# Two-layer graph attention over a binary adjacency, with row normalisation

A Trainium2 kernel in raw Bass, and a series of changes to it. Each change is traced through the code, then its result is given.

Each layer handles the 4096 rows in eight supertiles of 512, with eight steps `k` per supertile. GpSimd loads adjacency blocks and forms most weighted values in `split`, VectorE splits them into bf16 parts and makes the 0/1 masks, ScalarE does the compares, exponentials and part copies, and the tensor engine multiplies masks by weights into the `acc` banks. An epilogue shared by VectorE, GpSimd and ScalarE divides and normalises the finished rows, and the tensor engine turns and projects layer-0 rows into layer-1 values through the PSUM buffer `pg`. In the first supertile `pg` also carries the projected score pieces and the turned `wl1`. All order between engines comes from counting semaphores such as `s_set`, `grp_set`, `w_prod`, `w_vec`, `w_act` and `adj_landed`.

## The inputs

The reference program's inputs, by name, type and shape:

~~~text
x: float32 [4096, 64]
adj: int32 [4096, 4096]
L0_gnn_a: float32 [128, 1]
L1_gnn_W: float32 [64, 64]
L1_gnn_a: float32 [128, 1]
~~~

## The kernel

This version passes the check below. Parts that the changes do not touch are left out, as marked.

~~~python
from contextlib import ExitStack
import concourse.bass as bass
from concourse import mybir
P = 128
N = 4096
F = 64
NQ = 8
TI = 4
KB = 8
NB = 4
ROWS = TI * P
KP = 2
NU = KB // KP
UW = KP * P
FD = F + 1
PD = F + 2
SPLIT = 3
WC = SPLIT * FD
SR = 8
MR = 4
SLOPE = (0.01, 0.2)
EPS = 1e-5
BELOW, ABOVE = -40.0, 20.0
LEAST = 1e-30
WORD = 0xFFFFFFFF
NOT_BINARY = 0xC3C3C3C3
NARROW = 0xC4C4C4C4
BIT = (0x20202020, 0x04040404)
WEAKER = 2.0 ** 7
EPI = (13, 17)
CENTRES = 1
LEAD = 2
LOOKS = (3, 5, 6)
LATE_LOOKS = (2, 4, 5, 6, 3)
FEWER = 4
WEIGH = 2
XP = 4
LATE = 5
MEAN_STEPS = (4, 5, 6, 7)
LOTS = ((0, 1), (1, 2), (2, 4))
AT_W, AT_A, AT_D = 0, 128, 256
SUMS = 0
ALU = mybir.AluOpType
ACT = mybir.ActivationFunctionType
AX = mybir.AxisListType
F32 = mybir.dt.float32
BF16 = mybir.dt.bfloat16
FP8 = mybir.dt.float8e4
E5M2 = mybir.dt.float8e5
I32 = mybir.dt.int32
U32 = mybir.dt.uint32
U16 = mybir.dt.uint16
U8 = mybir.dt.uint8
I8 = mybir.dt.int8
def fast_attention(nc, x, adj, a0, w1, a1, x1_dram, out, flag, stored):
    with ExitStack() as ctx:
        def sb(name, shape, dt):
            return ctx.enter_context(nc.sbuf_tensor(name, shape, dt))
        def ps(name, shape, dt):
            return ctx.enter_context(nc.psum_tensor(name, shape, dt))
        def sem(name):
            return ctx.enter_context(nc.semaphore(name))
# ... lines 63 to 69 left out
        vsum = sb("vsum", [P, 2, F], F32)
        val = sb("val", [P, KB * NB, FD], F32)
        split = sb("split", [P, 2, NB, 2, 2, FD], F32)
        x_chunks = sb("x_chunks", [P, NQ * TI, F], F32)
# ... lines 74 to 101 left out
        def spare(q):
            return mask_t[:, q, :, :].rearrange("p u i -> p (u i)").bitcast(F32).rearrange("p (t d) -> p t d", d=F)
# ... lines 104 to 196 left out
        def parts_of(i):
            return split[:, is_odd(i)]
        def weights_of(layer, i):
            return wmov[:, layer].rearrange("p (g b) c -> p g b c", b=NB)[:, i]
        def top_of(i):
            return parts_of(i).rearrange("p b s r c -> p (b s r c)").bitcast(BF16)\
                .rearrange("p (b s r c h) -> p b s r c h", b=NB, s=2, r=2, h=2)[:, :, :, :, :, 1]
# ... lines 204 to 215 left out
        def stat_bank(layer):
            return pg[:, :] if layer else srcb[:, 1, :]
        def by_group(cols):
            return cols[:, :].rearrange("p (g b) -> p g b", b=NB)
        def wide(col, c):
            return col.unsqueeze(2).broadcast_to([P, TI, c])
        def later(count):
            return not isinstance(count, int) or count > 0
        def apart(eng, count):
            if not isinstance(count, int):
                eng.nop(nofuse=True)
        def is_first(q):
            return isinstance(q, int) and q == 0
        def is_second(q):
            return isinstance(q, int) and q == 1
        def is_third(q):
            return isinstance(q, int) and q == 2
        def is_last(q):
            return isinstance(q, int) and q == NQ - 1
        def is_odd(q):
            return int(q % 2)
        def all_supertiles(eng, body):
            for layer in range(2):
                body(layer, 0)
                body(layer, 1)
                body(layer, 2)
                with eng.Fori(0, (NQ - 4) // 2) as i:
                    body(layer, 2 * i + 3)
                    body(layer, 2 * i + 4)
                body(layer, NQ - 1)
        def pairs(q, m):
            return NU * (q - 1) + m + 1
        def pieces(q, m):
            return KB + pairs(q, m)
        def next_pair(q, m):
            return (q, m + 1) if m < NU - 1 else (q + 1, 0)
        def pair_ahead(layer, q, k):
            if layer == 1 or k % KP or is_last(q) and k == KB - KP or is_first(q) and k < KB - KP:
                return None
            return next_pair(q, k // KP)
        def mask_at(block):
            return block // KP, block % KP
        def is_weak(g):
            return mask_at(g)[1] == 1
        def lot_of(g):
            return [NB * g < piece * h1 for h0, h1 in LOTS].index(True)
        def b_lots(layer, g):
            if layer == 0:
                return 3 * lot_of(g) + (3 if is_weak(g) else 2)
            return 3 * len(LOTS) + 2 * (g + 1)
        def s_lots(layer, q):
            return 4 if layer else 2
        def before(layer, q):
            if is_first(q):
                return None if layer == 0 else (0, NQ - 1, NQ - 1)
            return layer, q - 1, NQ * layer + q - 1
        def multiply(eng, ops, layer, i):
            n = NQ * layer + i
            g = i
            cs = slice(NB * g, NB * g + NB)
            if layer == 1:
                eng.wait_ge(grp_set, 3 * (g + 1))
            elif i:
                eng.wait_ge(poss, max(i - 1, 1))
            eng.wait_ge(b_set, b_lots(layer, g))
            if n > 1:
                eng.wait_ge(w_vec, WEIGH * (n - 1))
                if layer == 1 and i - 2 >= LATE:
                    eng.wait_ge(w_pool, i - 1 - LATE)
                else:
                    eng.wait_ge(w_act, n - 1)
            ops.tensor_tensor(parts_of(i)[:, :, :, 0, :], val[:, cs, :].unsqueeze(2).broadcast_to([P, NB, 2, FD]),
                              bcol[:, :, cs].rearrange("p s b -> p b s").unsqueeze(3).broadcast_to([P, NB, 2, FD]),
                              ALU.mult).then_inc(w_prod, 1)
        def epilogue_sums(eng, ops, layer, q, Q):
            done, base = pdone[layer], EPI[layer] * q
            numf, tmpf = num[:, :, 0:F], tmp[:, :, 0:F]
            if layer == 1 and is_first(q):
                eng.wait_ge(pdone[0], EPI[0] * NQ)
            elif later(q):
                eng.wait_ge(done, base)
            eng.wait_ge(acc_free, TI * (Q + 1))
            eng.wait_ge(a_set, s_lots(layer, q))
            ops.tensor_tensor(num, part[:, :, 0, :], wide(acol[:, layer, 0, q, :], FD), ALU.mult)\
                .then_inc(done, 1)
            ops.tensor_tensor(tmp, part[:, :, 1, :], wide(acol[:, layer, 1, q, :], FD), ALU.mult)\
                .then_inc(done, 1)
            eng.wait_ge(done, base + 2)
# ... lines 304 to 364 left out
        def _(sp):
# ... lines 366 to 368 left out
            for s in range(2):
                for i in range(2):
                    sp.dma_start(ablk[i * F:(i + 1) * F, 2 * s + i:2 * s + i + 1], a0[s * F:(s + 1) * F, :])\
                        .then_inc(ablk_landed, 16)
            for i in range(2):
                sp.dma_start(wl1[i * F:(i + 1) * F, :], w1).then_inc(w_landed, 16)
# ... lines 375 to 385 left out
            def body(layer, q):
                if before(layer, q) is not None:
                    store(*before(layer, q)[0:2])
                if layer == 1:
                    load_resid(q)
# ... lines 391 to 394 left out
        def _(pool):
            nc.gpsimd.memset(ident[:, :], 0.0).then_inc(ident_zero, 1)
            nc.gpsimd.memset(odd[:, :], 0).then_inc(looked, 1)
            nc.gpsimd.memset(ones[:, :], 1.0).then_inc(ones_set, 1)
            nc.gpsimd.memset(ablk[:, :], 0.0).then_inc(ablk_zero, 1)
            nc.gpsimd.memset(mhalf, -0.5).then_inc(ones_set, 1)
            pool.wait_ge(ident_zero, 1)
            nc.gpsimd.affine_select(out=ident[:, :], in_=ident[:, :], compare_op=ALU.not_equal, fill=1.0,
                                    base=0, pattern=[[-1, P]], channel_multiplier=1).then_inc(ident_set, 1)
            nc.gpsimd.memset(val[:, :, F:FD], 1.0).then_inc(ones_col, 1)
            nc.gpsimd.memset(proj[:, :, :], 0.0).then_inc(proj_zero, 1)
            pool.wait_ge(ones_set, 2)
            def load_adj(q, u):
                if is_second(q):
                    pool.wait_ge(turned, KP * (u + 1))
                elif later(q):
                    pool.wait_ge(packed, pairs(q - 1, u))
                for h in range(KP):
                    cs = slice(h * P * NB, (h + 1) * P * NB)
                    nc.gpsimd.dma_start(enc8[h][:, u, :, cs], adj_v[q, u][:, :, cs]).then_inc(adj_landed[u][h], 16)
            pool.wait_ge(a_landed, 16)
            load_adj(0, 0)
            pool.wait_ge(x_landed[2], 16)
            load_adj(0, 1)
            load_adj(0, 2)
            pool.wait_ge(ones_col, 1)
            for i in range(KB):
                if NB * i % piece == 0:
                    pool.wait_ge(val_set, NB * i // piece + 1)
                multiply(pool, nc.gpsimd, 0, i)
                if i == 0:
                    load_adj(0, NU - 1)
                    pool.wait_ge(w_landed, 16 * 4)
                    pool.wait_ge(proj_zero, 1)
                    for j in range(2):
                        nc.gpsimd.tensor_copy(proj[j * F:(j + 1) * F, j, 0:F], wl1[j * F:(j + 1) * F, :])\
                            .then_inc(proj_low, 1)
                        pool.wait_ge(proj_low, j + 1)
                if i % KP == 1:
                    load_adj(1, i // KP)
            def body(layer, q):
                done = before(layer, q)
                stages = {0: epilogue_sums, 1: epilogue_empty_rows, 2: epilogue_divide, 4: epilogue_norm,
                          5: epilogue_end}
                loads = {0: (0,), 3: (1,), 5: (2,), 6: (3,)} if layer == 0 and not (is_first(q) or is_last(q)) else {}
                groups = {}
                if layer == 0 and not (is_first(q) or is_second(q)):
                    groups = {5: (q - 2,)}
                for k in range(KB):
                    if k < 5:
                        for u in loads.get(k, ()):
                            load_adj(q + 1, u)
                    if done is not None and k in stages:
                        stages[k](pool, nc.gpsimd, *done)
                    if k == 5:
                        for u in loads.get(k, ()):
                            load_adj(q + 1, u)
                    for g in groups.get(k, ()):
                        multiply(pool, nc.gpsimd, 1, g)
                    if k > 5:
                        for u in loads.get(k, ()):
                            load_adj(q + 1, u)
                    if layer == 0 and k == 6 and q >= 2:
                        add_values(q - 2)
            def change_layers():
                keep_late(5)
                add_values(NQ - 2)
                pool.wait_ge(pdone[0], EPI[0] * NQ - 4)
                multiply(pool, nc.gpsimd, 1, 6)
                pool.wait_ge(pdone[0], EPI[0] * NQ - 3)
                nc.gpsimd.tensor_tensor(rstd, var, mhalf, ALU.pow).then_inc(pdone[0], 1)
                keep_late(6)
                add_values(NQ - 1)
                keep_late(7)
            def keep_late(i):
                w = weights_of(1, i).rearrange("p b (s c) -> p b s c", s=2)[:, :, :, 0:2 * FD]
                pool.wait_ge(w_vec, WEIGH * (NQ + i) + 1)
                nc.gpsimd.tensor_copy(w, top_of(i).rearrange("p b s r c -> p b s (r c)")).then_inc(w_pool, 1)
            def add_values(g):
                pool.wait_ge(grp_set, 3 * g + 1)
                v = val[:, NB * g:NB * g + NB, 0:F]
                if g == 0:
                    nc.gpsimd.tensor_tensor(vsum[:, :, :], v[:, 0:2], v[:, 2:4], ALU.add).then_inc(val_summed, 1)
                else:
                    for h in range(2):
                        pool.wait_ge(val_summed, 2 * g - 1 + h)
                        nc.gpsimd.tensor_tensor(vsum[:, :, :], vsum[:, :, :], v[:, 2 * h:2 * h + 2], ALU.add)\
                            .then_inc(val_summed, 1)
            for layer in range(2):
                for q in range(NQ):
                    if layer == 1 and is_first(q):
                        change_layers()
                    else:
                        body(layer, q)
            pool.wait_ge(mean_set, 2)
            pool.wait_ge(lone_set, 1)
            pool.wait_ge(packed, pairs(NQ - 1, NU - 1))
            nc.gpsimd.tensor_tensor(lone_mean, wide(lone[:, :], F), meanv[:, :].unsqueeze(1).broadcast_to([P, TI, F]),
                                    ALU.mult).then_inc(lone_mean_set, 1)
            pool.wait_ge(var_end, 1)
            nc.gpsimd.tensor_tensor(rstd, var, mhalf, ALU.pow).then_inc(rstd_end, 1)
        @block.scalar
        def _(act):
# ... lines 498 to 516 left out
            def even_out(weak, sets, g=0):
                act.wait_ge(b_set, sets)
                apart(act, g)
                nc.scalar.activation(weak, weak, ACT.Copy, scale=WEAKER).then_inc(b_set, 1)
            def exps_of_group(g, odd):
                d, b = by_group(dcen), bcol[:, :, :].rearrange("p s (g b) -> p s g b", b=NB)[:, :, g]
                act.wait_ge(dcen_set, g + 1 + len(LOTS))
                apart(act, g)
                nc.scalar.activation(b[:, 0], d[:, g], ACT.Exp)
                nc.scalar.activation(b[:, 1], d[:, g], ACT.Exp, scale=SLOPE[1]).then_inc(b_set, 2 - odd)
                if odd:
                    even_out(b, b_lots(1, g) - 1, g)
            def exps_of_s(layer, q0, q1):
                act.wait_ge(scen_set, s_lots(layer, q0))
                for side, scale in ((0, 1 - SLOPE[layer]), (1, SLOPE[layer] - 1)):
                    nc.scalar.activation(acol[:, layer, side, q0:q1, :].rearrange("p q t -> p (q t)"),
                                         scen[:, side, TI * q0:TI * q1], ACT.Exp, scale=scale).then_inc(a_set, 1)
            def keep_parts(layer, i):
                n = NQ * layer + i
                w = weights_of(layer, i).rearrange("p b (s c) -> p b s c", s=2)[:, :, :, 0:2 * FD]
                act.wait_ge(w_vec, WEIGH * n + 1)
                nc.scalar.copy(w, top_of(i).rearrange("p b s r c -> p b s (r c)")).then_inc(w_act, 1)
            def copy_turned(g):
                act.wait_ge(rows_turned, g + 1)
                if later(g):
                    act.wait_ge(projected, g)
                apart(act, g)
                nc.scalar.copy(xt[:, :, :], pg[:, 0:TI * F].rearrange("p (h i) -> p h i", i=P)).then_inc(xt_set, 1)
            def group_values(g):
                act.wait_ge(projected, g + 1)
                apart(act, g)
                v = pg[:, 0:TI * PD].rearrange("p (b c) -> p b c", c=PD)
                vv = val[:, :, :].rearrange("p (g b) c -> p g b c", b=NB)
                dd = dcol[:, 1, :].rearrange("p (g b) -> p g b", b=NB)
                nc.scalar.copy(vv[:, g, :, 0:F], v[:, :, 0:F]).then_inc(grp_set, 1)
                nc.scalar.copy(dd[:, g, :], v[:, :, F]).then_inc(grp_set, 1)
                nc.scalar.copy(scol[:, 1, g, :], v[:, :, F + 1]).then_inc(grp_set, 1)
            def elu(q):
                act.wait_ge(pdone[1], EPI[1] * q + 9)
                nc.scalar.activation(tmp[:, :, 0:F], tmp[:, :, 0:F], ACT.Exp).then_inc(elu_exp, 1)
            def compare(layer, q, k):
                Q = NQ * layer + q
                u = KB * Q + k
                if k == 0:
                    act.wait_ge(spread, Q + 1)
                if layer == 0 and is_first(q):
                    act.wait_ge(d_set, lot_of(k) + 1)
                if later(u - SR + 1):
# ... lines 565 to 571 left out
            def body(layer, q):
                done = before(layer, q)
                for k in range(KB):
                    if layer == 1 and is_first(q) and k == KB - 1:
                        copy_turned(NQ - 1)
                        group_values(NQ - 1)
                        exps_of_group(NQ - 1, 1)
                    if layer == 0 and is_first(q) and k == 0:
                        exps_of_lot(0)
                    compare(layer, q, k)
                    if layer == 0 and is_first(q):
                        if k in (1, 3):
                            exps_of_lot(k // KP + 1)
                        keep_parts(0, k)
                        if k == 2:
                            act.wait_ge(wt_turned, 1)
                            act.wait_ge(s_set, 4)
                            nc.scalar.copy(wt[:, :], pg[0:F, AT_W:AT_W + P]).then_inc(wt_copied, 1)
                        if k == 6:
                            exps_of_s(0, 0, NQ)
                    if layer == 0 and not (is_first(q) or is_second(q)):
                        if k == (5 if is_third(q) else 3):
                            exps_of_group(q - 2, is_odd(q))
                        if k == 1 and not is_third(q):
                            keep_parts(1, q - 3)
                    if layer == 1 and is_first(q):
                        if k == 0:
                            group_values(NQ - 2)
                        if k == 2:
                            exps_of_group(NQ - 2, 0)
                    if layer == 1 and is_second(q) and k == 1:
                        exps_of_s(1, 0, NQ)
                    if layer == 0 and done is not None and k == 0 and not is_second(q):
                        group_values(q - 2)
                    if layer == 0 and done is not None and k == KB - 1:
                        copy_turned(done[1])
                    if done is not None and done[0] == 1 and k == 5:
                        elu(done[1])
            all_supertiles(act, body)
            act.wait_ge(pdone[1], EPI[1] * (NQ - 1))
            for t in range(TI - 1):
                act.wait_ge(tile_summed, t + 1)
                nc.scalar.activation(num[:, t, :], part[:, t, 0, :], ACT.Copy, scale=acol[:, 1, 0, NQ - 1, t:t + 1])\
                    .then_inc(side_scaled, 1)
            act.wait_ge(low_end, 1)
            nc.scalar.activation(tmp[:, :, 0:F], tmp[:, :, 0:F], ACT.Exp).then_inc(elu_exp, 1)
        @block.vector
        def _(dve):
            def look(n, made):
                dve.wait_ge(masked, made)
                dve.wait_ge(looked, n + 1)
                nc.vector.scalar_tensor_tensor(odd[:, :], mask_pairs[:, n, :], NOT_BINARY, odd[:, :],
                                               ALU.bitwise_and, ALU.bitwise_or).then_inc(looked, 1)
            def pack(q, m):
                for h in range(KP):
                    dve.wait_ge(adj_landed[m][h], 16 * (q + 1))
                if not (is_second(q) and m < 2):
                    dve.wait_ge(turned, pieces(q, m) - 2)
                apart(dve, q)
# ... lines 631 to 647 left out
            def over_rows(a, tiles):
                return a.unsqueeze(1).broadcast_to([P, tiles, F])
# ... lines 650 to 658 left out
            def centre_group(g):
                centre(1, by_group(dcen)[:, g], by_group(dcol[:, 1, :])[:, g])
            def take_max(layer):
                dve.wait_ge(max_spread, layer + 1)
                nc.vector.tensor_copy(cmax[:, layer, 0:1], stat_bank(layer)[:, P:P + 1]).then_inc(cmax_set, 1)
# ... lines 664 to 669 left out
            def sum_s(q):
                cs = slice(TI * q, TI * q + TI)
                times(TI * q, TI * q + TI, 0, s_prod).then_inc(s_first, 1)
                dve.wait_ge(s_first, q + 1)
                nc.vector.tensor_reduce(scol[:, 0, q, :], s_prod[:, cs], AX.X, ALU.add).then_inc(s_set, 1)
            def take_pieces(n):
                h0, h1 = LOTS[n]
# ... lines 677 to 686 left out
            def set_scur(Q, layer, q):
                if later(Q):
                    dve.wait_ge(spread, Q)
                nc.vector.tensor_copy(scur[:, :], scol[:, layer, q, :]).then_inc(scur_set, 1)
            def weigh(layer, i):
                n = NQ * layer + i
                both, top = parts_of(i), top_of(i)
                rest = both[:, :, :, 1, :]
                w = weights_of(layer, i).rearrange("p b (s r c) -> p b s r c", s=2, r=SPLIT)
                dve.wait_ge(w_prod, n + 1)
                nc.vector.tensor_tensor(rest, both[:, :, :, 0, :], top[:, :, :, 0, :], ALU.subtract)\
                    .then_inc(w_vec, 1)
                dve.wait_ge(w_vec, WEIGH * n + 1)
                nc.vector.tensor_tensor(w[:, :, :, 2, :], rest, top[:, :, :, 1, :], ALU.subtract)\
                    .then_inc(w_vec, 1)
            def negative(layer, q, k):
                u = KB * (NQ * layer + q) + k
                m, bit = mask_at(k)
                dve.wait_ge(signs, u + 1)
                if layer == 0:
                    dve.wait_ge(masked, k + 1 if is_first(q) else pieces(q, m))
                nc.vector.scalar_tensor_tensor(neg32[:, k % SR, :], mask_t[:, q, m, :], BIT[bit],
                                               neg32[:, k % SR, :], ALU.bitwise_and, ALU.bitwise_and)\
# ... lines 710 to 780 left out
            sum_s(0)
            dve.wait_ge(s_set, 1)
            set_scur(0, 0, 0)
            spread_max(0)
# ... lines 785 to 792 left out
            def change_layers():
                done = before(1, 0)
                for k in range(KB):
                    if k == 7:
                        multiply(dve, nc.vector, 1, 7)
                        weigh(1, 7)
                    negative(1, 0, k)
                    positive(1, 0, k)
                    if k == 0:
                        sum_parts(*done)
                        dve.wait_ge(grp_set, 3 * (NQ - 1))
                        centre_group(NQ - 2)
                    if k == 6:
                        dve.wait_ge(grp_set, 3 * NQ)
                        centre_group(NQ - 1)
                        clip_s(1, 0, NQ)
                    if k == 1:
                        epilogue_sums(dve, nc.vector, *done)
                    if k == 2:
                        epilogue_empty_rows(dve, nc.vector, *done)
                        take_reciprocal(*done[0:2])
                        set_scur(NQ + 1, 1, 1)
                    if k == 3:
                        nc.vector.tensor_copy(lone[:, :], zero_row).then_inc(lone_set, 1)
                        epilogue_divide(dve, nc.vector, *done)
                        take_stats(*done)
                        epilogue_norm(dve, nc.vector, *done)
                    if k == 4:
                        epilogue_end(dve, nc.vector, *done)
                        weigh(1, 6)
            def body(layer, q):
# ... lines 824 to 826 left out
                Q = NQ * layer + q
                done = before(layer, q)
                for k in range(KB):
# ... lines 830 to 867 left out
                    if layer == 1 and is_second(q) and k == 1:
                        take_mean(1)
                    if layer == 1 and is_second(q) and k == 3:
                        find_limits(1)
                    if layer == 0 and is_first(q):
                        if k == 4:
                            dve.wait_ge(s_set, 4)
                            clip_s(0, 0, NQ)
                        if k == 3:
                            dve.wait_ge(proj_zero, 1)
                            dve.wait_ge(wa_ready, 1)
                            for i in range(2):
                                nc.vector.tensor_copy(proj[i * F:(i + 1) * F, i, F:PD],
                                                      pg[i * F:(i + 1) * F, AT_A:AT_A + 2]).then_inc(proj_set, 1)
                    if layer == 0 and is_second(q):
                        if k == 1:
                            take_mean(0)
                        if k == 3:
                            find_limits(0)
                    if k == 2:
                        if not is_last(q):
                            set_scur(Q + 1, layer, q + 1)
                        elif layer == 0:
                            set_scur(NQ, 1, 0)
                    if layer == 0 and is_third(q):
                        if k == 1:
                            dve.wait_ge(grp_set, 3 * CENTRES)
                            find_max(1, NB * CENTRES)
                        if k == 2:
                            spread_max(1)
                        if k == 3:
                            take_max(1)
                    if layer == 0 and not (is_first(q) or is_second(q)):
                        if k == (4 if is_third(q) else 1):
                            dve.wait_ge(grp_set, 3 * (q - 1))
                            apart(dve, q)
                            centre_group(q - 2)
                        if k == 7:
                            weigh(1, q - 2)
            def finish():
                q, Q = NQ - 1, 2 * NQ - 1
                numf, tmpf = num[:, :, 0:F], tmp[:, :, 0:F]
                dve.wait_ge(pdone[1], EPI[1] * (q - 1) + 2)
                dve.wait_ge(a_set, s_lots(1, q))
                def sum_tile(t):
                    if t < TI - 1:
                        dve.wait_ge(acc_ready, (TI - 1) * Q + t + 1)
                    else:
                        dve.wait_ge(mm_done, KB * (Q + 1))
                    nc.vector.tensor_reduce(
                        part[:, t, :, :],
                        acc[t][:, 0:2 * WC].rearrange("p (s r c) -> p s c r", s=2, r=SPLIT),
                        AX.X, ALU.add).then_inc(tile_summed, 1)
                def add_sides(t):
                    dve.wait_ge(side_scaled, t + 1)
                    nc.vector.scalar_tensor_tensor(num[:, t, :], part[:, t, 1, :], acol[:, 1, 1, q, t:t + 1],
                                                   num[:, t, :], ALU.mult, ALU.add).then_inc(tile_added, 1)
                sum_tile(0)
                for t in range(1, TI):
                    sum_tile(t)
                    add_sides(t - 1)
                dve.wait_ge(tile_summed, TI)
                nc.vector.tensor_scalar(num[:, TI - 1, :], part[:, TI - 1, 0, :], acol[:, 1, 0, q, TI - 1:TI], None, ALU.mult)\
                    .then_inc(side_scaled, 1)
                add_sides(TI - 1)
                dve.wait_ge(tile_added, TI)
                nc.vector.tensor_tensor(den, num[:, :, F], lone[:, :], ALU.add).then_inc(rows_end, 1)
                dve.wait_ge(lone_mean_set, 1)
                nc.vector.tensor_tensor(numf, numf, lone_mean, ALU.add).then_inc(rows_end, 1)
                dve.wait_ge(rows_end, 1)
                nc.vector.reciprocal(rden, den).then_inc(recips, 1)
                dve.wait_ge(recips, 2 * NQ)
                dve.wait_ge(rows_end, 2)
                nc.vector.tensor_tensor(numf, numf, wide(rden, F), ALU.mult).then_inc(rows_end, 1)
                dve.wait_ge(rows_end, 3)
                nc.vector.tensor_scalar(tmpf, numf, 0.0, None, ALU.min).then_inc(low_end, 1)
                dve.wait_ge(res_landed, 16 * NQ)
                nc.vector.scalar_tensor_tensor(numf, numf, 0.0, resid[:, :, :], ALU.max, ALU.add).then_inc(rows_end, 1)
                dve.wait_ge(rows_end, 4)
                dve.wait_ge(elu_exp, NQ)
                nc.vector.scalar_tensor_tensor(numf, tmpf, -1.0, numf, ALU.add, ALU.add).then_inc(rows_end, 1)
                dve.wait_ge(rows_end, 5)
                for t in range(TI):
                    ins = nc.vector.bn_stats(bst[:, t, :], num[:, t, 0:F])
                ins.then_inc(rows_end, 1)
                dve.wait_ge(rows_end, 6)
                for t in range(TI):
                    ins = nc.vector.bn_aggr(mv[:, t, :], bst[:, t, :])
                ins.then_inc(rows_end, 1)
                dve.wait_ge(rows_end, 7)
                nc.vector.tensor_scalar(var, mv[:, :, 1], EPS, None, ALU.add).then_inc(var_end, 1)
                nc.vector.tensor_tensor(numf, numf, wide(mv[:, :, 0], F), ALU.subtract).then_inc(rows_end, 1)
                dve.wait_ge(rows_end, 8)
                dve.wait_ge(rstd_end, 1)
                dve.wait_ge(stored, 16 * (2 * NQ - 1))
                nc.vector.tensor_tensor(xout[:, :, :], numf, wide(rstd, F), ALU.mult).then_inc(out_end, 1)
# ... lines 964 to 966 left out
        def _(pe):
# ... lines 968 to 973 left out
            def turn_single(k):
                pe.wait_ge(adj_landed[k // KP][k % KP], 16)
                turn_words(enc[:, k // KP, :, k % KP * P:(k % KP + 1) * P], k)
# ... lines 977 to 979 left out
            def spread_rows(Q, bank):
                pe.wait_ge(scur_set, Q + 1)
                if later(Q - 1):
                    pe.wait_ge(signs, KB * (Q - 1))
                elif Q == 1:
                    pe.wait_ge(cmax_set, 1)
                for t in range(TI):
                    ins = nc.tensor.transpose(srcb[:, bank, t * P:(t + 1) * P], scur[:, t:t + 1].broadcast_to([P, P]),
                                              ident[:, :])
                ins.then_inc(spread, 1)
# ... lines 990 to 996 left out
            def turn_group(g):
                pe.wait_ge(pdone[0], EPI[0] * (g + 1))
                if later(g):
                    pe.wait_ge(grp_set, 3 * g)
                else:
                    pe.wait_ge(mean_set, 1)
                if is_second(g):
                    pe.wait_ge(cmax_set, 2)
                apart(pe, g)
# ... lines 1006 to 1009 left out
            def project_group(g):
                if is_first(g):
                    pe.wait_ge(proj_low, 2)
                pe.wait_ge(xt_set, g + 1)
                for h in range(TI // 2):
                    ins = nc.tensor.matmul(pg[:, 2 * h * PD:2 * (h + 1) * PD], xt[:, h, :],
                                           proj[:, :, :].rearrange("p t c -> p (t c)"), start=True, stop=True)
                ins.then_inc(projected, 1)
            def products(layer, q, k, between):
                Q = NQ * layer + q
                u = KB * Q + k
                pe.wait_ge(poss, u + 1)
                apart(pe, q)
                if is_first(q):
                    pe.wait_ge(w_vec, WEIGH * (NQ * layer + k + 1))
                    if layer == 1 and k >= LATE:
                        pe.wait_ge(w_pool, k - LATE + 1)
                    else:
                        pe.wait_ge(w_act, NQ * layer + k + 1)
                for t in range(TI):
                    if t == TI // 2:
                        between()
                    if k == 0 and later(Q):
                        pe.wait_ge(acc_free, TI * (Q - 1) + t + 1)
                        apart(pe, q)
                    for b in range(NB):
                        c = NB * k + b
                        for side, m in enumerate((pos8[:, k % MR], neg8[:, k % SR])):
                            first = k == 0 and b == 0 and side == 0
                            last = k == KB - 1 and b == NB - 1 and side == 1
                            ins = nc.tensor.matmul(
                                acc[t][:, side * WC:(side + 1) * WC], m[:, t * P:(t + 1) * P, b],
# ... lines 1042 to 1066 left out
            def mean_pass(h):
                if h == 0:
                    pe.wait_ge(share_set, 1)
                    pe.wait_ge(proj_set, 2)
                    pe.wait_ge(s_set, 4)
                    pe.wait_ge(x_landed[0], 16)
                ins = nc.tensor.matmul(pg[:, :], share[:, :].broadcast_to([P, P]), x_chunks[:, h * piece:(h + 1) * piece],
                                       start=h == 0, stop=h == XP - 1)
                if h == XP - 1:
                    ins.then_inc(mean_ps, 1)
            def turn_piece(h):
                pe.wait_ge(x_landed[h], 16)
                for n in range(TI):
                    c = h * piece + 2 * n
                    ins = nc.tensor.transpose(acc[h][:, n * P:(n + 1) * P],
                                              x_chunks[:, c:c + 2, :].rearrange("p t d -> p (t d)"), ident[:, :])
                ins.then_inc(x_turned, 1)
            def project_piece(h):
                if h < XP - 1:
                    pe.wait_ge(xt_act, h)
                else:
                    pe.wait_ge(xt_dve, 1)
                for n in range(TI * (h - 1), TI * h):
                    ins = nc.tensor.matmul(pg[:, AT_D + 4 * n:AT_D + 4 * n + 4], xt_all[:, n, :], ablk[:, :],
                                           start=True, stop=True)
                ins.then_inc(sd_made, 1)
            pe.wait_ge(ones_set, 2)
            pe.wait_ge(ident_set, 1)
            turn_piece(1)
            turn_stat(0)
            turn_piece(2)
            spread_stat(0)
            spread_rows(0, 0)
            turn_piece(3)
            turn_single(0)
            pe.wait_ge(ablk_landed, 16 * 4)
            project_piece(1)
            turn_single(1)
            def body(layer, q):
                Q = NQ * layer + q
                done = before(layer, q)
                for k in range(KB):
                    def between():
                        if layer == 0 and is_first(q) and k + LEAD < KB:
                            turn_single(k + LEAD)
                        elif pair_ahead(layer, q, k):
                            turn_pair(*pair_ahead(layer, q, k))
                        if layer == 0 and is_first(q) and k in MEAN_STEPS:
                            mean_pass(MEAN_STEPS.index(k))
                        if layer == 0 and is_first(q) and k == 0:
                            pe.wait_ge(s_set, 3)
                            pe.wait_ge(w_landed, 16 * 4)
                            nc.tensor.transpose(pg[0:F, AT_W:AT_W + P], wl1[:, :], ident[:, :]).then_inc(wt_turned, 1)
                            project_piece(2)
                            project_piece(3)
                        if layer == 0 and is_first(q) and k == 2:
                            pe.wait_ge(wt_copied, 1)
                            nc.tensor.matmul(pg[:, AT_A:AT_A + 2], wt[:, :], att1[:, :], start=True, stop=True)\
                                .then_inc(wa_ready, 1)
                        if layer == 1 and is_second(q) and k == 0:
                            pe.wait_ge(val_summed, 2 * NQ - 1)
                            nc.tensor.matmul(pg[:, 0:2 * F], share[:, :].broadcast_to([P, P]), vsum[:, :, :],
                                             start=True, stop=True).then_inc(mean_ps, 1)
                        if layer == 0 and is_third(q) and k == 2:
                            spread_stat(1)
                        if layer == 0 and done is not None:
                            if k == 5:
                                turn_group(done[1])
                            if k == 6:
                                project_group(done[1])
                        if layer == 1 and is_first(q) and k == 4:
                            turn_group(NQ - 1)
                    if layer == 0 and is_third(q) and k == 2:
                        pe.wait_ge(grp_set, 3 * CENTRES)
                        turn_stat(1)
                    if layer == 1 and is_first(q) and k == 5:
                        project_group(NQ - 1)
                    if layer == 1 and is_last(q) and k == 6:
                        pe.wait_ge(ok_set, 2)
                        nc.tensor.transpose(pg[0:1, P:2 * P], ok[:, 0:1], ident[:, :]).then_inc(ok_turned, 1)
                    if k == 3:
                        if not is_last(q):
                            spread_rows(Q + 1, (q + 1) % 2)
                        elif layer == 0:
                            spread_rows(NQ, 0)
                    if layer == 1 and is_last(q) and k >= KB - 2:
                        if k == KB - 2:
                            last_two_steps()
                    else:
                        products(layer, q, k, between)
            all_supertiles(pe, body)
def general_attention(nc, x, adj, a0, w1, a1, out):
    R = N // P
    G = R // TI
    NV = 10
    ROW_STEPS = (4, 8)
    with ExitStack() as ctx:
        def sb(name, shape, dt):
            return ctx.enter_context(nc.sbuf_tensor(name, shape, dt))
        def sem(name):
            return ctx.enter_context(nc.semaphore(name))
# ... lines 1168 to 1193 left out
        spread_ps = ctx.enter_context(nc.psum_tensor("g_spread_ps", [P, TI, P], F32))
        turn_ps = ctx.enter_context(nc.psum_tensor("g_turn_ps", [P, 2, TI, P], F32))
        sum_ps = ctx.enter_context(nc.psum_tensor("g_sum_ps", [P, F], F32))
        xct_ps = ctx.enter_context(nc.psum_tensor("g_xct_ps", [F, P], F32))
        h_ps = ctx.enter_context(nc.psum_tensor("g_h_ps", [P, F], F32))
# ... lines 1199 to 1223 left out
        def values(layer):
            return hg[:, :, :] if layer else xg[:, 0]
        def apart(eng, count):
            if not isinstance(count, int):
                eng.nop(nofuse=True)
# ... lines 1229 to 1249 left out
        @block.gpsimd
        def _(pool):
            nc.gpsimd.memset(ident[:, :], 0.0).then_inc(ident_zero, 1)
            nc.gpsimd.memset(mhalf[:, :], -0.5).then_inc(constants, 1)
            pool.wait_ge(ident_zero, 1)
            nc.gpsimd.affine_select(out=ident[:, :], in_=ident[:, :], compare_op=ALU.not_equal, fill=1.0,
                                    base=0, pattern=[[-1, P]], channel_multiplier=1).then_inc(constants, 1)
            pool.wait_ge(constants, 2)
            with pool.Fori(0, 2 * R) as n:
                pool.wait_ge(var_set, n + 1)
                nc.gpsimd.tensor_tensor(rstd[:, :], var[:, :], mhalf[:, :], ALU.pow).then_inc(rstd_set, 1)
        @block.scalar
        def _(act):
# ... lines 1263 to 1416 left out
def program(nc, x, adj, a0, w1, a1, x1_dram, out):
    with nc.sbuf_tensor("spread_flag", [1, 1], I32) as flag, nc.semaphore("stored") as stored:
# ... lines 1419 to 1421 left out
        with nc.If(too_far > 0):
            nc.gpsimd.wait_ge(stored, 16 * 2 * NQ)
            general_attention(nc, x, adj, a0, w1, a1, out)
def kernel(x, adj, L0_gnn_a, L1_gnn_W, L1_gnn_a):
# ... lines 1426 to 1431 left out
    for name, a in (("x", x), ("adj", adj), ("a0", L0_gnn_a), ("w1", L1_gnn_W), ("a1", L1_gnn_a)):
        a = _np.ascontiguousarray(a)
        arrays[f"in_{name}"] = a
        args.append(nc.dram_tensor(f"in_{name}", a.shape, _mybir.dt.from_np(a.dtype), kind="ExternalInput").ap())
    args.append(nc.dram_tensor("x1_rows", (N, F), F32, kind="Internal").ap())
    args.append(nc.dram_tensor("out_0", (N, F), F32, kind="ExternalOutput").ap())
# ... lines 1438 to 1441 left out
~~~

## The check

Each version is built for the chip and then run in the instruction-level simulator with its race detector on. The run must end, and the outputs must be finite and agree with the reference within bounds. A version can fail by a data race (a PSUM bank conflict among them), a semaphore race, a deadlock, NaN or inf, wrong values, a read of memory that it has not written, or a refusal by the build. The simulator fills memory that was never written with NaN and refuses most reads of bytes that still belong to an earlier tile.

## Change 1, to the kernel above

This one passes the check and is taken as given; later changes start from it.

~~~diff
--- before.py
+++ after.py
@@ -35,7 +35,6 @@
 FEWER = 4
 WEIGH = 2
 XP = 4
-LATE = 5
 MEAN_STEPS = (4, 5, 6, 7)
 LOTS = ((0, 1), (1, 2), (2, 4))
 AT_W, AT_A, AT_D = 0, 128, 256
@@ -280,10 +279,7 @@
             eng.wait_ge(b_set, b_lots(layer, g))
             if n > 1:
                 eng.wait_ge(w_vec, WEIGH * (n - 1))
-                if layer == 1 and i - 2 >= LATE:
-                    eng.wait_ge(w_pool, i - 1 - LATE)
-                else:
-                    eng.wait_ge(w_act, n - 1)
+                eng.wait_ge(w_act, n - 1)
             ops.tensor_tensor(parts_of(i)[:, :, :, 0, :], val[:, cs, :].unsqueeze(2).broadcast_to([P, NB, 2, FD]),
                               bcol[:, :, cs].rearrange("p s b -> p b s").unsqueeze(3).broadcast_to([P, NB, 2, FD]),
                               ALU.mult).then_inc(w_prod, 1)
@@ -438,38 +434,31 @@
                           5: epilogue_end}
                 loads = {0: (0,), 3: (1,), 5: (2,), 6: (3,)} if layer == 0 and not (is_first(q) or is_last(q)) else {}
                 groups = {}
-                if layer == 0 and not (is_first(q) or is_second(q)):
-                    groups = {5: (q - 2,)}
+                if layer == 0 and not (is_first(q) or is_second(q) or is_third(q)):
+                    groups = {2: (q - 3,), 5: (q - 2,)} if is_last(q) else {2: (q - 3,)}
                 for k in range(KB):
                     if k < 5:
                         for u in loads.get(k, ()):
                             load_adj(q + 1, u)
                     if done is not None and k in stages:
                         stages[k](pool, nc.gpsimd, *done)
-                    if k == 5:
+                    if k >= 5:
                         for u in loads.get(k, ()):
                             load_adj(q + 1, u)
                     for g in groups.get(k, ()):
                         multiply(pool, nc.gpsimd, 1, g)
-                    if k > 5:
-                        for u in loads.get(k, ()):
-                            load_adj(q + 1, u)
                     if layer == 0 and k == 6 and q >= 2:
                         add_values(q - 2)
             def change_layers():
-                keep_late(5)
                 add_values(NQ - 2)
                 pool.wait_ge(pdone[0], EPI[0] * NQ - 4)
                 multiply(pool, nc.gpsimd, 1, 6)
                 pool.wait_ge(pdone[0], EPI[0] * NQ - 3)
                 nc.gpsimd.tensor_tensor(rstd, var, mhalf, ALU.pow).then_inc(pdone[0], 1)
-                keep_late(6)
+                w = weights_of(1, 7).rearrange("p b (s c) -> p b s c", s=2)[:, :, :, 0:2 * FD]
+                pool.wait_ge(w_vec, WEIGH * (NQ + 7) + 1)
+                nc.gpsimd.tensor_copy(w, top_of(7).rearrange("p b s r c -> p b s (r c)")).then_inc(w_pool, 1)
                 add_values(NQ - 1)
-                keep_late(7)
-            def keep_late(i):
-                w = weights_of(1, i).rearrange("p b (s c) -> p b s c", s=2)[:, :, :, 0:2 * FD]
-                pool.wait_ge(w_vec, WEIGH * (NQ + i) + 1)
-                nc.gpsimd.tensor_copy(w, top_of(i).rearrange("p b s r c -> p b s (r c)")).then_inc(w_pool, 1)
             def add_values(g):
                 pool.wait_ge(grp_set, 3 * g + 1)
                 v = val[:, NB * g:NB * g + NB, 0:F]
@@ -585,26 +574,32 @@
                         keep_parts(0, k)
                         if k == 2:
                             act.wait_ge(wt_turned, 1)
-                            act.wait_ge(s_set, 4)
                             nc.scalar.copy(wt[:, :], pg[0:F, AT_W:AT_W + P]).then_inc(wt_copied, 1)
                         if k == 6:
                             exps_of_s(0, 0, NQ)
-                    if layer == 0 and not (is_first(q) or is_second(q)):
-                        if k == (5 if is_third(q) else 3):
+                    if layer == 0 and not (is_first(q) or is_second(q) or is_last(q)):
+                        if k == 6:
                             exps_of_group(q - 2, is_odd(q))
-                        if k == 1 and not is_third(q):
+                    if layer == 0 and is_last(q):
+                        if k == 4:
+                            exps_of_group(q - 2, 1)
+                        if k == 5:
                             keep_parts(1, q - 3)
                     if layer == 1 and is_first(q):
                         if k == 0:
                             group_values(NQ - 2)
                         if k == 2:
                             exps_of_group(NQ - 2, 0)
+                        if k in (0, 6):
+                            keep_parts(1, {0: 5, 6: 6}[k])
                     if layer == 1 and is_second(q) and k == 1:
                         exps_of_s(1, 0, NQ)
                     if layer == 0 and done is not None and k == 0 and not is_second(q):
                         group_values(q - 2)
                     if layer == 0 and done is not None and k == KB - 1:
                         copy_turned(done[1])
+                        if not (is_second(q) or is_third(q) or is_last(q)):
+                            keep_parts(1, q - 3)
                     if done is not None and done[0] == 1 and k == 5:
                         elu(done[1])
             all_supertiles(act, body)
@@ -898,11 +893,13 @@
                         if k == 3:
                             take_max(1)
                     if layer == 0 and not (is_first(q) or is_second(q)):
-                        if k == (4 if is_third(q) else 1):
+                        if k == (1 if is_last(q) else 4):
                             dve.wait_ge(grp_set, 3 * (q - 1))
                             apart(dve, q)
                             centre_group(q - 2)
-                        if k == 7:
+                        if k == (4 if is_last(q) else 6) and not is_third(q):
+                            weigh(1, q - 3)
+                        if k == 6 and is_last(q):
                             weigh(1, q - 2)
             def finish():
                 q, Q = NQ - 1, 2 * NQ - 1
@@ -1022,8 +1019,8 @@
                 apart(pe, q)
                 if is_first(q):
                     pe.wait_ge(w_vec, WEIGH * (NQ * layer + k + 1))
-                    if layer == 1 and k >= LATE:
-                        pe.wait_ge(w_pool, k - LATE + 1)
+                    if layer == 1 and k == KB - 1:
+                        pe.wait_ge(w_pool, 1)
                     else:
                         pe.wait_ge(w_act, NQ * layer + k + 1)
                 for t in range(TI):
~~~

## Change 2, on top of change 1

~~~diff
--- before.py
+++ after.py
@@ -574,6 +574,7 @@
                         keep_parts(0, k)
                         if k == 2:
                             act.wait_ge(wt_turned, 1)
+                            act.wait_ge(s_set, 4)
                             nc.scalar.copy(wt[:, :], pg[0:F, AT_W:AT_W + P]).then_inc(wt_copied, 1)
                         if k == 6:
                             exps_of_s(0, 0, NQ)
@@ -893,7 +894,7 @@
                         if k == 3:
                             take_max(1)
                     if layer == 0 and not (is_first(q) or is_second(q)):
-                        if k == (1 if is_last(q) else 4):
+                        if k == (4 if is_third(q) else 1):
                             dve.wait_ge(grp_set, 3 * (q - 1))
                             apart(dve, q)
                             centre_group(q - 2)
~~~

The change makes ScalarE wait for `s_set` to reach 4 before copying `wt`, and moves `centre_group` from step 4 to step 1 in the supertiles between the third and the last. Two things are to be checked: whether `grp_set` reaches `3 * (q - 1)` at step 1 without a circular wait, and whether the `wt` copy reads `pg` while no other engine accesses that bank.

ScalarE calls `group_values(q - 2)` at step 0 of each layer-0 supertile from the third on, and each call raises `grp_set` by 3. After that call the count is `3 * (q - 1)`, the number VectorE now awaits at step 1. The call needs `projected` at q - 1, raised by `project_group(done[1])` at the tensor engine's step 6 of supertile q - 1, which needs `copy_turned` from ScalarE's step 7 there. From the third supertile on, ScalarE also awaits there `centre_group` (step 4 in the third, step 1 later), and from the fourth on `weigh` of step 6. No printed wait in this chain names VectorE work from step 1 of supertile q onward, so no circle closes. `take_max(1)` precedes too, at step 3 of the third supertile.

The tensor engine writes `pg` at step 0 with the `wl1` transpose and pieces 2 and 3. VectorE clips all eight supertiles' scores at `s_set` 4, and `mean_pass(0)` overwrites the bank after it and after `proj_set` 2. The copy follows that count and, through `wa_ready`, precedes `mean_pass(0)`. The `AT_A` matmul waits for `wt_copied`, and VectorE's step-3 read for `wa_ready`, so the copy has the bank alone.

Verdict: it passes the check.

Result: the version passed the check.

## Change 3, on top of change 1

~~~diff
--- before.py
+++ after.py
@@ -447,6 +447,9 @@
                             load_adj(q + 1, u)
                     for g in groups.get(k, ()):
                         multiply(pool, nc.gpsimd, 1, g)
+                    if k > 5:
+                        for u in loads.get(k, ()):
+                            load_adj(q + 1, u)
                     if layer == 0 and k == 6 and q >= 2:
                         add_values(q - 2)
             def change_layers():
@@ -574,6 +577,7 @@
                         keep_parts(0, k)
                         if k == 2:
                             act.wait_ge(wt_turned, 1)
+                            act.wait_ge(s_set, 4)
                             nc.scalar.copy(wt[:, :], pg[0:F, AT_W:AT_W + P]).then_inc(wt_copied, 1)
                         if k == 6:
                             exps_of_s(0, 0, NQ)
~~~

The change adds a `load_adj` loop for steps above 5 after `multiply` in the GpSimd body, and makes ScalarE wait for `s_set` to reach 4 before copying `wt`. Two things are to be checked: whether each `adj_landed[u][h]` rises by exactly 16 per supertile, as `pack` counts, and whether `s_set` reaches 4 without needing a ScalarE step that follows the wait.

In the version it starts from, `if k >= 5:` already issues the loads of steps 5 and 6. The added `if k > 5:` issues those of step 6 again, and `loads` maps 6 to `(3,)` in layer-0 supertiles 1 to 6. At q = 1, `adj_landed[3][0]` stands at 32 from `load_adj(0, NU - 1)` and `load_adj(1, 3)`. The first `load_adj(2, 3)` waits for `packed` at `pairs(1, 3)` = 4 and raises the count to 48. The second finds 4 already reached and writes the same bytes of `enc8[0]`, toward 64. Nothing awaits 48 in between. The Trainium skill's DMA page says that one queue does not order two DMAs' writes; only a wait on the first's completion does. The two writes race.

Their source is the same, so the bytes agree, but the count is also wrong: `pack(3, 3)` awaits 64, which the extra load supplies. That fault comes later.

For `s_set`, pieces 2 and 3 are projected at the tensor engine's step 0, and its wait for `wt_copied` stands at step 2, so the projections need nothing from the copy.

Verdict: it fails with a data race.

Result: the version failed with a data race.

~~~text
RaceCondition: Single-core race (core 0)
WRITE(enc) without proper synchronization with prior op WRITE(enc) that updates adj_landed3_0 to 48, but this WRITE only waited on adj_landed3_0 >= 32. Both are SDMA packets (numbered per (queue, engine) ring, over the whole run, in the order their producers registered them): prior is packets on SWDGE queue 0 (qPoolDynamic) engines 0,1,2,3,4,5,6,7,8,9,10,11,12,13,14,15 (#22 on engine 0); current is packets on SWDGE queue 0 (qPoolDynamic) engines 0,1,2,3,4,5,6,7,8,9,10,11,12,13,14,15 (#24 on engine 0): same ring (engine 0), but no packet from #22 up to (not including) #24 carries DMB or WB, and [cut]
[cut]
~~~

## Change 4, on top of change 1

~~~diff
--- before.py
+++ after.py
@@ -1111,11 +1111,10 @@
                         if layer == 0 and is_first(q) and k in MEAN_STEPS:
                             mean_pass(MEAN_STEPS.index(k))
                         if layer == 0 and is_first(q) and k == 0:
-                            pe.wait_ge(s_set, 3)
+                            project_piece(2)
+                            project_piece(3)
                             pe.wait_ge(w_landed, 16 * 4)
                             nc.tensor.transpose(pg[0:F, AT_W:AT_W + P], wl1[:, :], ident[:, :]).then_inc(wt_turned, 1)
-                            project_piece(2)
-                            project_piece(3)
                         if layer == 0 and is_first(q) and k == 2:
                             pe.wait_ge(wt_copied, 1)
                             nc.tensor.matmul(pg[:, AT_A:AT_A + 2], wt[:, :], att1[:, :], start=True, stop=True)\
~~~

The change issues `project_piece(2)` and `project_piece(3)` ahead of the `wl1` transpose in the first supertile and removes the tensor engine's wait for `s_set` to reach 3. Two things are to be checked: whether VectorE has finished reading `pg` for the earlier piece before `project_piece(2)` writes that bank, and whether the transpose and the `wt` copy stay apart from VectorE's reads of the later pieces.

`mean_pass` fills `pg[:, :]` with a quarter of 32 chunks of 64 columns, 512 fp32, so `pg` is one 2 KiB bank. `project_piece(1)` writes columns 256 to 271 on all partitions, VectorE takes them out, and `project_piece(2)` writes 272 to 287. The removed `pe.wait_ge(s_set, 3)` counted VectorE's score work between the two. The printed waits left there are `adj_landed`, `poss` 1, `w_vec` 2, `w_act` 1 and `xt_act` 2. Of these `poss` and `w_vec` are VectorE's, and they count the step-0 mask and the weights of group 0, which lies in lot 0 and needs piece 0 alone. None counts the read of piece 1. The tensor engine therefore writes the bank while VectorE's read is unordered against it. The Trainium skill's PSUM page makes this a collision even at disjoint columns of one bank and quadrant.

The second place is faulty too: the `wl1` transpose now follows `project_piece(3)` behind only `w_landed`, so VectorE's reads of pieces 2 and 3 are not fenced from it. `project_piece(2)` is issued earlier, so its conflict is met first.

Verdict: it fails with a data race.

Result: the version failed with a data race.

~~~text
PsumBankConflict: PSUM bank conflict (core 0): PE WRITE(pg) and the earlier DVE READ(pg) both use PSUM bank 5, partitions 0-31, and nothing orders them: the earlier instruction is DVE instruction #20 and engine PE is only synchronized with DVE instructions through #18. Two engines may not access one 2048-byte PSUM bank within the same 32-partition quadrant at the same time, reads included and whether or not their bytes overlap (here partitions 0-127 on DVE and 0-127 on PE): the bank is one single-ported RAM per partition and the hardware does not arbitrate. On trn2 the NEFF runs to completion and NRT reports TRAINIUM_NC_ERROR_TYPE_PSUM_COLLISION (NRT_EXEC_COMPLETED_WITH_ERR, code 1004), a colliding read can return corrupted data and a colliding Activation or DVE write is mostly dropped; measured for every pairing of a PE write, an Activation read or write and a DVE read or write in one block, clean across quadrants and across banks. Order the two with a semaphore wait, or put them on different banks. (neuron-cc's scheduler fences such pairs, in a pass concourse does not run; Tile serializes the accesses to each PSUM bank.)
[cut]
~~~
